# Reassigning the weight hi/lo splitting among the engines, and moving the pair weighting of the final phase to GpSimd

A Trainium2 kernel in raw Bass, reviewed for correctness before it was run.

## The reference

~~~python
import numpy as np
import jax
import jax.numpy as jnp
def _softmax(x, axis=-1):
    return jax.nn.softmax(x, axis=axis)
def _gelu(x):
    return jax.nn.gelu(x, approximate=True)
def _silu(x):
    return jax.nn.silu(x)
def _sigmoid(x):
    return jax.nn.sigmoid(x)
def _layernorm(x, axis=-1, eps=1e-05):
    m = jnp.mean(x, axis=axis, keepdims=True)
    v = jnp.var(x, axis=axis, keepdims=True)
    return (x - m) / jnp.sqrt(v + eps)
def _scatter_add(tgt, idx, src, axis=0):
    return tgt.at[idx].add(src)
def _segment_sum(src, seg, n):
    return jax.ops.segment_sum(src, seg, n)
kernel_name = 'mk_sandwich_d1_jaxref_r8_a56e11'
def setup_inputs(seed: int=0):
    np.random.seed(seed)
    _w = jnp.asarray
    def _L0_attn_setup():
        import jax, jax.numpy as jnp
        import numpy as np
        DIM = 128
        BATCH = 4
        SEQ = 512
        key = jax.random.key(seed)
        ks = jax.random.split(key, 5)
        s = 1.0 / np.sqrt(DIM)
        x = jax.random.normal(ks[0], (BATCH, SEQ, DIM), dtype=jnp.float32)
        W_in = jax.random.uniform(ks[1], (DIM, DIM), jnp.float32, -s, s)
        b_in = jax.random.uniform(ks[2], (DIM,), jnp.float32, -s, s)
        W_out = jax.random.uniform(ks[3], (DIM, DIM), jnp.float32, -s, s)
        b_out = jax.random.uniform(ks[4], (DIM,), jnp.float32, -s, s)
        decay = jnp.float32(0.25)
        mix = jnp.float32(0.5)
        return {'x': x, 'W_in': W_in, 'b_in': b_in, 'W_out': W_out, 'b_out': b_out, 'decay': decay, 'mix': mix}
    _L0_attn_in = _L0_attn_setup()
    def _L0_ffn_setup():
        import jax, jax.numpy as jnp
        import numpy as np
        E = 8
        TOPK = 2
        D = 128
        F = 512
        B, S = (2, 64)
        def _gmm(x, W, expert_onehot):
            return jnp.einsum('te,td,edf->tf', expert_onehot, x, W)
        key = jax.random.key(seed)
        k1, k2, k3, k4, k5 = jax.random.split(key, 5)
        scale_d = 1.0 / np.sqrt(D)
        scale_f = 1.0 / np.sqrt(F)
        return {'inputs': jax.random.normal(k1, (B, S, D), jnp.float32), 'gate_kernel': jax.random.normal(k2, (D, E), jnp.float32) * scale_d, 'w0': jax.random.normal(k3, (E, D, F), jnp.float32) * scale_d, 'w1': jax.random.normal(k4, (E, D, F), jnp.float32) * scale_d, 'wo': jax.random.normal(k5, (E, F, D), jnp.float32) * scale_f}
    _L0_ffn_in = _L0_ffn_setup()
    _d = {'L0_attn_x': _L0_attn_in['x'], 'L0_attn_W_in': _L0_attn_in['W_in'], 'L0_attn_b_in': _L0_attn_in['b_in'], 'L0_attn_W_out': _L0_attn_in['W_out'], 'L0_attn_b_out': _L0_attn_in['b_out'], 'L0_attn_decay': _L0_attn_in['decay'], 'L0_attn_mix': _L0_attn_in['mix'], 'L0_ffn_gate_kernel': _L0_ffn_in['gate_kernel'], 'L0_ffn_w0': _L0_ffn_in['w0'], 'L0_ffn_w1': _L0_ffn_in['w1'], 'L0_ffn_wo': _L0_ffn_in['wo']}
    _x0 = _d['L0_attn_x']
    _d['L0_attn_x'] = jax.random.normal(jax.random.fold_in(jax.random.key(seed), 1), (8, 512, 128), dtype=_x0.dtype)
    del _x0
    return _d
def reference(L0_attn_x, L0_attn_W_in, L0_attn_b_in, L0_attn_W_out, L0_attn_b_out, L0_attn_decay, L0_attn_mix, L0_ffn_gate_kernel, L0_ffn_w0, L0_ffn_w1, L0_ffn_wo):
    def _L0_attn_ref(x, W_in, b_in, W_out, b_out, decay, mix):
        import jax, jax.numpy as jnp
        import numpy as np
        DIM = 128
        BATCH = 4
        SEQ = 512
        shifted = jnp.pad(x, ((0, 0), (1, 0), (0, 0)))[:, :-1]
        inp = mix * x + (1.0 - mix) * shifted
        h = jax.nn.relu(jnp.einsum('bsd,ed->bse', inp, W_in) + b_in)
        def step(state, h_t):
            state = state * decay + h_t
            return (state, state)
        h_t_major = jnp.swapaxes(h, 0, 1)
        _, states = jax.lax.scan(step, jnp.zeros((x.shape[0], x.shape[2]), x.dtype), h_t_major)
        states = jnp.swapaxes(states, 0, 1)
        return jnp.einsum('bsd,ed->bse', states, W_out) + b_out
    def _L0_ffn_ref(inputs, gate_kernel, w0, w1, wo):
        import jax, jax.numpy as jnp
        import numpy as np
        E = 8
        TOPK = 2
        D = 128
        F = 512
        B, S = (2, 64)
        def _gmm(x, W, expert_onehot):
            return jnp.einsum('te,td,edf->tf', expert_onehot, x, W)
        dtype = inputs.dtype
        gate_logits = jnp.einsum('bsd,de->bse', inputs, gate_kernel)
        weights, selected_experts = jax.lax.top_k(gate_logits, TOPK)
        weights = jax.nn.softmax(weights.astype(jnp.float32), axis=-1).astype(dtype)
        inputs_2d = jnp.reshape(inputs, (-1, D))
        flat_sel = jnp.ravel(selected_experts)
        sort_idx = jnp.argsort(flat_sel)
        rep = jnp.repeat(inputs_2d, TOPK, axis=0)
        sorted_hidden = jnp.take(rep, sort_idx, axis=0)
        T = flat_sel.shape[0]
        group_sizes = jnp.zeros((E,), jnp.int32).at[flat_sel].add(1)
        expert_ids = jnp.repeat(jnp.arange(E), group_sizes, total_repeat_length=T)
        onehot = jax.nn.one_hot(expert_ids, E, dtype=dtype)
        layer_1 = _gmm(sorted_hidden, w0, onehot)
        layer_2 = _gmm(sorted_hidden, w1, onehot)
        intermediate = jax.nn.silu(layer_1) * layer_2
        layer_3 = _gmm(intermediate, wo, onehot)
        unsort = jnp.take(layer_3, jnp.argsort(sort_idx), axis=0)
        combined = unsort * jnp.ravel(weights)[:, None]
        out = jnp.sum(combined.reshape(-1, TOPK, D), axis=1)
        return out.reshape(inputs.shape).astype(dtype)
    x = L0_attn_x
    x = x + _layernorm(_L0_attn_ref(_layernorm(x, axis=-1), L0_attn_W_in, L0_attn_b_in, L0_attn_W_out, L0_attn_b_out, L0_attn_decay, L0_attn_mix), axis=-1)
    x = x + _layernorm(_L0_ffn_ref(_layernorm(x, axis=-1), L0_ffn_gate_kernel, L0_ffn_w0, L0_ffn_w1, L0_ffn_wo), axis=-1)
    return x
_drawn_inputs = setup_inputs
def setup_inputs(seed=0):
    import zlib
    import numpy as np
    out = dict(_drawn_inputs(seed))
    spreads = {}
    factors = {}
    for name, (base, spread) in spreads.items():
        noise = np.random.default_rng([zlib.crc32(name.encode()), seed]).standard_normal(out[name].shape)
        drawn = base * np.exp(spread * noise) if base else spread * noise
        out[name] = jnp.asarray(drawn.astype(out[name].dtype))
    for name, factor in factors.items():
        out[name] = (out[name] * factor).astype(out[name].dtype)
    return out
~~~

## The kernel before

This version passed the check below.

Parts that the change does not touch are left out, as marked.

~~~python
from contextlib import ExitStack
import concourse.bass as bass
from concourse import mybir
F32 = mybir.dt.float32
F32R = mybir.dt.float32r
BF16 = mybir.dt.bfloat16
I32 = mybir.dt.int32
U32 = mybir.dt.uint32
ALU = mybir.AluOpType
ACT = mybir.ActivationFunctionType
AX = mybir.AxisListType
P = 128
B, S, D = 8, 512, 128
E, F, K = 8, 512, 2
T = B * S
G = S // P
FC = F // P
EPS = 1e-5
REGION = T + P
ROW = D + 2
UNROLL = 8
TILES = T * K // P + E - 1
LEAD = -TILES % UNROLL
SPARE = TILES - T * K // P
NO_PAIR = 2 * K * T
WCOLS = E * F
W_CHUNKS = WCOLS // D
BIAS_ROWS = 96
Y_SLOTS = 4
def sandwich_kernel(nc, x_in, w_in_in, b_in_in, w_out_in, b_out_in, decay_in, mix_in,
                    gate_in, w0_in, w1_in, wo_in, out):
    ctx = ExitStack()
    with ctx:
        def sb(name, shape, dt=F32):
            return ctx.enter_context(nc.sbuf_tensor("sb_" + name, shape, dt))
        def sem(name):
            return ctx.enter_context(nc.semaphore(name))
        def pair(name, shape, dt=F32):
            return [sb(f"{name}{n}", shape, dt) for n in range(2)]
        expert_rows = nc.dram_tensor("expert_rows", [E * REGION + SPARE * P, ROW], F32)
        pair_rows = nc.dram_tensor("pair_rows", [T * K, D], F32)
# ... lines 42 to 127 left out
        sd4, rs4, nm4 = pair("sd4_", [P, G]), pair("rs4_", [P, G]), pair("nm4_", [P, G])
        bank = [ctx.enter_context(nc.psum_tensor(f"bank{n}", [P, 512], F32)) for n in range(8)]
        p_xn1T, p_hidden, p_attn, p_xn2T, p_gate, p_rank = bank[:6]
        p_xeT, p_l1, p_l2, p_gatedT = bank[:4]
        p_y = bank[4:6]
        s_x = [sem("x_batch0_in"), sem("x_batch1_in"), sem("x_batch2_in"), sem("x_rest_in")]
        s_small, s_bias_in = sem("small_in"), sem("bias_in")
        s_w_in = [sem("w0_in"), sem("w1_in"), sem("wo_in")]
        s_w_hi = [sem("w0_hi"), sem("w1_hi"), sem("wo_hi")]
        s_w_lo, s_w_lo_late = sem("w_lo"), sem("w_lo_late")
        s_pool_const, s_pool_step, s_const = sem("pool_const"), sem("pool_step"), sem("const")
        s_wT_ps, s_wT = sem("wT_ps"), sem("wT")
        s_apart = sem("waited_apart")
        names_a = ("stats1 mv1 sd1 rs1 xn1 xn1T_ps shifted mixed hidden_ps hidden states attn_ps "
                   "nm1 nm3 stats2 mv2 sd2 rs2 nm2 normed2 x1 stats3 mv3 sd3 rs3 xn2 xn2T_ps xn2T gate_ps "
                   "gap top8 choice choice_f onehot taken total rank_ps rank place4 place")
        a = {n: sem("a_" + n) for n in names_a.split()}
        s_sent = [sem("rows_sent_even"), sem("rows_sent_odd")]
        s_count_ps, s_b, s_table, s_pads = sem("count_ps"), sem("b_step"), sem("table"), sem("pads")
        s_exp = sem("exp")
        names_c = "xeT_ps x_hi x_lo l1_ps l2_ps silu gated gatedT_ps g_hi g_lo y_ps y"
        c = {n: sem("c_" + n) for n in names_c.split()}
        s_rows_in = [sem(f"tile_in{n}") for n in range(UNROLL)]
        s_y_sent = [sem(f"y_sent{n}") for n in range(Y_SLOTS)]
        names_d = "m stats mv scaled sd inv rs nm normed out"
        d = {n: sem("d_" + n) for n in names_d.split()}
        s_pairs_in = [sem("pairs_in_even"), sem("pairs_in_odd")]
        s_out = sem("out_written")
        def wait(eng, s, value):
            if not (isinstance(value, int) and value <= 0):
                eng.wait_ge(s, value)
        def wait_apart(eng, s, value):
            eng.wait_ge(s, value).then_inc(s_apart, 1)
        def in_range(n, count):
            return not isinstance(n, int) or 0 <= n < count
        def steps_of(*steps):
            for step, b, n in steps:
                if in_range(b, B):
                    step(b, n)
        def rounds_of_a(eng, a_round):
            for i in (-2, -1, 0, 1):
                a_round(i, i % 2)
# ... lines 170 to 172 left out
            for i in range(B - 2, B + 2):
                a_round(i, i % 2)
        def rounds_of_d(eng, a_round):
            for i in (0, 1, 2):
                a_round(i, i % 2)
# ... lines 178 to 180 left out
            for i in (B - 1, B):
                a_round(i, i % 2)
        def rounds_of_tiles(eng, a_round):
            for r in range(UNROLL - LEAD):
                a_round(0, r)
            with eng.Fori(UNROLL, TILES + LEAD - UNROLL + 1, UNROLL) as base:
                for r in range(-LEAD, UNROLL - LEAD):
                    a_round(base, r)
            for r in range(-LEAD, 3 - LEAD):
                a_round(TILES + LEAD, r)
        def rests(eng, first, end):
            return eng.tensor_tensor(w_parts[:, first:end, 1, :], w_raw_chunks[:, first:end],
                                     w_parts[:, first:end, 0, :].bitcast(F32), ALU.subtract)
        def x_tile(b):
            return lambda j: x[:, bass.ds(b * G + j, 1), :].rearrange("p o d -> p (o d)")
        def m_tile(b):
            return lambda j: pairs_in[:, bass.ds(b, 1), j, 0, :].rearrange("p o d -> p (o d)")
        def tiles_of(t, b):
            return t[:, bass.ds(b * G, G)]
        def pad_experts(eng, first_expert):
            eng.wait_ge(s_b, 2)
            for e in range(first_expert, E, 2):
                first = eng.value_load(pad_start_i[0:1, e:e + 1], min_val=e * REGION,
                                       max_val=e * REGION + T)
                eng.dma_start(expert_rows[bass.ds(first, P), :], pad_row[:]).then_inc(s_pads, 16)
        block = ctx.enter_context(nc.Block())
        @block.sync
        def _(sp):
# ... lines 209 to 217 left out
            for n, w in enumerate((w0_in, w1_in)):
                sp.dma_start(w_raw[:, n * WCOLS:(n + 1) * WCOLS].rearrange(
                    "p (e f) -> p e f", e=E), w.rearrange("e d f -> d e f")
                             ).then_inc(s_w_in[n], 16)
            sp.dma_start(w_raw[:, 2 * WCOLS:].rearrange("p (e c n) -> p e c n", e=E, c=FC),
                         wo_in.rearrange("e (c p) n -> p e c n", p=P)).then_inc(s_w_in[2], 16)
            pad_experts(sp, 0)
            sp.wait_ge(s_table, 1)
            def first_row(t):
                return sp.value_load(tile_row_i[0:1, bass.ds(t, 1)], min_val=0,
                                     max_val=E * REGION + (SPARE - 1) * P)
            def load_tile(first, r):
                sp.dma_start(taken_rows[r][:],
                             expert_rows[bass.ds(first, P), :]).then_inc(s_rows_in[r], 16)
            ahead = [first_row(r) for r in range(4)]
            sp.wait_ge(s_pads, 16 * E)
# ... lines 234 to 247 left out
            def load_pairs(b, par):
                sp.dma_start(pairs_in[:, bass.ds(b, 1)].rearrange("p o j k d -> p (o j k d)"),
                             pairs[bass.ds(b, 1)].rearrange("o p j k d -> (o p) j k d")
                             ).then_inc(s_pairs_in[par], 16)
            for b in (0, 1):
                load_pairs(b, b)
            with sp.Fori(2, B - 1, 2) as b:
                for r in (0, 1):
                    sp.wait_ge(s_pairs_in[r], 8 * b)
                    load_pairs(b + r, r)
            results = out.rearrange("b (j p) d -> b p j d", p=P)
# ... lines 259 to 264 left out
        def _(pool):
# ... lines 266 to 268 left out
            pool.memset(ones_b[:], 1.0)
            pool.memset(pad_row[:], 0.0).then_inc(s_pool_step, 1)
            pool.wait_ge(s_pool_step, 1)
            pool.affine_select(out=ident[:], in_=ident[:], compare_op=ALU.not_equal, fill=1.0,
                               base=0, pattern=[[-1, P]], channel_multiplier=1)
            pool.affine_select(out=before_b[:], in_=before_b[:], compare_op=ALU.is_gt, fill=0.0,
                               base=0, pattern=[[1, P]], channel_multiplier=-1)
            pool.memset(pad_row[:, D:D + 1], float(NO_PAIR))
            pool.iota(expert_i[:], pattern=[[1, E]], base=0, channel_multiplier=0)
            pool.iota(token2_i[:], pattern=[[2 * P, B * G]], base=0, channel_multiplier=2)
            pool.iota(tile_i[:], pattern=[[1, TILES]], base=0,
                      channel_multiplier=0).then_inc(s_pool_const, 1)
            pool.wait_ge(s_pool_const, 1)
            for n in range(SPARE):
                first = E * REGION + n * P
                pool.dma_start(expert_rows[first:first + P, :], pad_row[:]).then_inc(s_sent[1], 16)
            pool.wait_ge(s_w_in[0], 16)
            pool.tensor_copy(w_parts[:, 0:W_CHUNKS, 0, :],
                             w_raw_chunks[:, 0:W_CHUNKS]).then_inc(s_w_hi[0], 1)
            pool.wait_ge(s_w_hi[0], 1)
            rests(pool, 0, W_CHUNKS).then_inc(s_w_lo, 1)
            pool.wait_ge(s_w_hi[1], 1)
            rests(pool, W_CHUNKS, W_CHUNKS + W_CHUNKS // 2).then_inc(s_w_lo, 1)
            def a_round(i, par):
                b = i - 2
                if in_range(b, B):
                    wait_apart(pool, a["place"], b + 1)
                    for j in range(G):
                        for k in range(K):
                            pool.indirect_dma_start(
                                expert_rows[:, :],
                                bass.IndirectOffsetOnAxis(ap=place[par][:, k, j:j + 1], axis=0),
                                row[par][:, j, :], None).then_inc(s_sent[par], 16)
            rounds_of_a(pool, a_round)
            def c_round(base, r):
                t = base + (r - 3)
                if in_range(t, TILES):
                    slot = (r - 3) % Y_SLOTS
                    wait_apart(pool, c["y"], t + 1)
                    pool.indirect_dma_start(
                        pair_rows[:, :], bass.IndirectOffsetOnAxis(ap=y_pair[slot][:, 0:1], axis=0),
                        y_rows[slot][:], None, bounds_check=T * K - 1,
                        oob_is_err=False).then_inc(s_y_sent[slot], 16)
            rounds_of_tiles(pool, c_round)
            def add(b, par):
                pool.wait_ge(d["normed"], b + 1)
                pool.tensor_tensor(tiles_of(x, b), tiles_of(x, b), normed4[par],
                                   ALU.add).then_inc(d["out"], 1)
            with pool.Fori(0, B - 1, 2) as b:
                for r in (0, 1):
                    add(b + r, r)
        @block.scalar
        def _(act):
            for to, of in ((decay, decay_in), (mix, mix_in)):
                act.dma_start(to[:], of.rearrange("(o n) -> o n", o=1).broadcast_to(
                    [P, 1])).then_inc(s_small, 16)
            act.dma_start(w_in[:], w_in_in).then_inc(s_small, 16)
            act.dma_start(w_out[:], w_out_in).then_inc(s_small, 16)
            act.dma_start(b_in[:], b_in_in.rearrange("(p o) -> p o", o=1)).then_inc(s_small, 16)
            act.wait_ge(s_const, 1)
            def root(to, of, name_in, name_out):
# ... lines 330 to 333 left out
                return step
            def normalise(to, of, rs, nm, s_done):
                for j in range(G):
                    last = act.activation(to(j), of(j), ACT.Identity, scale=rs[:, j:j + 1],
                                          bias=nm[:, j:j + 1])
                last.then_inc(s_done, 1)
            root1, root2, root3 = (root(*of) for of in (
                (sd1, mv1, "mv1", "sd1"), (sd2, mv2, "mv2", "sd2"), (sd3, mv3, "mv3", "sd3")))
# ... lines 342 to 365 left out
            def turned(b, n):
                act.wait_ge(a["xn2T_ps"], b + 1)
                act.activation(xn2T[:], p_xn2T[:], ACT.Copy).then_inc(a["xn2T"], 1)
            def a_round(i, par):
                now, one, two, nxt = i, i - 1, i - 2, i + 1
                odd = 1 - par
                steps_of((turned, two, par), (root2, one, odd), (normalise2, one, odd),
                         (normalise1, nxt, odd), (relu, now, par), (root1, i + 2, par),
                         (shift, nxt, odd), (root3, one, odd), (normalise3, one, odd))
            rounds_of_a(act, a_round)
            act.wait_ge(s_w_in[2], 16)
            act.activation(w_parts[:, 2 * W_CHUNKS:, 0, :], w_raw_chunks[:, 2 * W_CHUNKS:],
                           ACT.Copy).then_inc(s_w_hi[2], 1)
            pad_experts(act, 1)
            act.activation(unused[:], eps[:], ACT.Silu)
            def c_round(base, r):
                t = base + r
                if in_range(t, TILES):
                    act.wait_ge(c["xeT_ps"], t + 1)
                    act.activation(x_hi[r % 2][:], p_xeT[:, 0:P], ACT.Copy).then_inc(c["x_hi"], 1)
                t = base + (r - 1)
                if in_range(t, TILES):
                    act.wait_ge(c["l1_ps"], t + 1)
                    act.activation(silu[(r - 1) % 2][:], p_l1[:],
                                   ACT.Silu).then_inc(c["silu"], 1)
                t = base + (r - 2)
                if in_range(t, TILES):
                    act.wait_ge(c["gatedT_ps"], t + 1)
                    act.activation(g_hi[r % 2][:], p_gatedT[:], ACT.Copy).then_inc(c["g_hi"], 1)
            rounds_of_tiles(act, c_round)
            act.wait_ge(a["gap"], B)
            act.activation(weight[:, 1, :], logit_gap[:], ACT.Exp).then_inc(s_exp, 1)
            def d_round(i, par):
                b = i - 1
                if in_range(b, B):
                    wait(act, d["out"], b - 1)
                    act.wait_ge(d["nm"], b + 1)
                    normalise(lambda j: normed4[1 - par][:, j, :],
                              m_tile(b), rs4[1 - par], nm4[1 - par], d["normed"])
                if in_range(i, B):
                    act.wait_ge(d["scaled"], i + 1)
                    act.activation(sd4[par][:], scaled_var[par][:], ACT.Sqrt,
                                   bias=eps[:]).then_inc(d["sd"], 1)
            rounds_of_d(act, d_round)
        @block.vector
        def _(dve):
# ... lines 412 to 415 left out
            def constants():
# ... lines 417 to 422 left out
                dve.tensor_scalar(one_minus_mix[:], mix[:], -1.0, 1.0, ALU.mult,
                                  ALU.add).then_inc(s_const, 1)
                dve.tensor_scalar(decay_row[:].rearrange("p (j n) -> p j n", j=G),
                                  ones_f[:, None, :].broadcast_to([P, G, P]), decay[:], None,
# ... lines 427 to 430 left out
            def split_bias():
# ... lines 432 to 434 left out
                dve.tensor_tensor(b_rest[:], b_rows[:], b_part[0][:],
                                  ALU.subtract).then_inc(s_const, 1)
                dve.wait_ge(s_const, 4)
                dve.tensor_copy(b_part[1][:], b_rest[:]).then_inc(s_const, 1)
                dve.wait_ge(s_const, 5)
                dve.tensor_tensor(b_rest2[:], b_rest[:], b_part[1][:],
                                  ALU.subtract).then_inc(s_const, 1)
                dve.wait_ge(s_const, 6)
                dve.tensor_copy(b_part[2][:], b_rest2[:]).then_inc(s_const, 1)
                dve.wait_ge(s_const, 7)
                for n in range(3):
                    last = dve.tensor_copy(b_parts[32 * n:32 * n + 1, :],
                                           b_part[n][32 * n:32 * n + 1, :])
                last.then_inc(s_const, 1)
            def stats(to, rows, s_stats):
                for j in range(G):
                    last = dve.bn_stats(to[:, j, :], rows(j))
                last.then_inc(s_stats, 1)
            def mean_var(mv, of, b, s_stats, s_mv):
                wait_apart(dve, s_stats, b + 1)
                for j in range(G):
                    last = dve.bn_aggr(mv[:, j, :], of[:, j, :])
                last.then_inc(s_mv, 1)
            def minus_mean_over_sd(nm, mv, rs, b, s_rs, s_nm):
                dve.wait_ge(s_rs, b + 1)
                dve.scalar_tensor_tensor(out=nm[:], in0=mv[:, :, 0], scalar=-1.0, in1=rs[:],
                                         op0=ALU.mult, op1=ALU.mult).then_inc(s_nm, 1)
            norms = {1: (stats1, mv1, sd1, rs1, nm1), 2: (stats2, mv2, sd2, rs2, nm2),
                     3: (stats3, mv3, sd3, rs3, nm3)}
# ... lines 464 to 467 left out
            def rs_step(k):
                def step(b, n):
                    dve.wait_ge(a[f"sd{k}"], b + 1)
                    dve.reciprocal(norms[k][3][n][:], norms[k][2][n][:]).then_inc(a[f"rs{k}"], 1)
                return step
            def nm_step(k):
# ... lines 474 to 490 left out
            def mix_rows(b, n):
                dve.wait_ge(a["shifted"], b + 1)
                dve.scalar_tensor_tensor(out=mixed, in0=p_xn1T[:], scalar=mix[:], in1=shifted,
                                         op0=ALU.mult, op1=ALU.add).then_inc(a["mixed"], 1)
            def scan(b, n):
                if isinstance(b, int) and b == 0:
                    split_bias()
                dve.wait_ge(a["hidden"], b + 1)
                dve.tensor_tensor_scan(states[:], decay_row[:], hidden, 0.0, ALU.mult,
                                       ALU.add).then_inc(a["states"], 1)
            def residual(b, n):
                dve.wait_ge(a["normed2"], b + 1)
                dve.tensor_tensor(tiles_of(x, b), tiles_of(x, b), normed2[:],
                                  ALU.add).then_inc(a["x1"], 1)
            logits = p_gate[:, 0:G * E].rearrange("p (j e) -> p j e", j=G)
            def top(b, n):
                wait_apart(dve, a["gate_ps"], b + 1)
                for j in range(G):
                    last = dve.max(top8[n][:, j, :], logits[:, j, :])
                last.then_inc(a["top8"], 1)
            def top_experts(b, n):
                wait_apart(dve, a["top8"], b + 1)
                for j in range(G):
                    last = dve.max_index(choice8[n][:, j, :], top8[n][:, j, :], logits[:, j, :])
                last.then_inc(a["choice"], 1)
                dve.tensor_tensor(logit_gap[:, bass.ds(b * G, G)], top8[n][:, :, 1],
                                  top8[n][:, :, 0], ALU.subtract).then_inc(a["gap"], 1)
            def choices(b, n):
                dve.wait_ge(a["choice"], b + 1)
# ... lines 520 to 530 left out
            def taken_by(b, n):
                dve.wait_ge(a["onehot"], b + 1)
                dve.tensor_tensor(taken[n][:, 0:G, :], onehot[n][:, 0], onehot[n][:, 1],
                                  ALU.add).then_inc(a["taken"], 1)
            def taken_so_far(b, n):
                dve.wait_ge(a["taken"], b + 1)
                with nc.allow_low_precision("whole numbers up to 32"):
                    dve.tensor_reduce(taken[1 - n][:, G, :],
                                      taken[n][:].rearrange("p j e -> p e j"), axis=AX.X,
                                      op=ALU.add).then_inc(a["total"], 1)
            def rank(b, n):
                dve.wait_ge(a["rank_ps"], b + 1)
                dve.tensor_tensor(rank_f[n][:],
                                  p_rank[:, 0:G * E].rearrange("p (j e) -> p j e", j=G),
                                  region_f[:, None, :].broadcast_to([P, G, E]),
                                  ALU.add).then_inc(a["rank"], 1)
            def chosen_rank(b, n):
                dve.wait_ge(a["rank"], b + 1)
                for k in range(K):
                    last = dve.tensor_tensor(place4[n][:, k], onehot[n][:, k], rank_f[n][:],
                                             ALU.mult)
                last.then_inc(a["place4"], 1)
            def places(b, n):
                dve.wait_ge(a["place4"], b + 1)
                with nc.allow_low_precision("whole numbers below 2 ** 24"):
                    dve.tensor_reduce(place[n][:], place4[n][:], axis=AX.X,
                                      op=ALU.add).then_inc(a["place"], 1)
            def a_round(i, par):
                now, one, two, nx2 = i, i - 1, i - 2, i + 2
                odd = 1 - par
                steps_of((sums2, one, odd), (means2, one, odd), (mix_rows, now, par),
                         (inverse2, one, odd), (offset2, one, odd), (sums1, nx2, par),
                         (top, two, par), (means1, nx2, par), (top_experts, two, par),
                         (residual, one, odd), (choices, two, par), (one_hot, two, par),
                         (taken_by, two, par), (sums3, one, odd), (taken_so_far, two, par),
                         (scan, now, par), (means3, one, odd), (inverse1, nx2, par),
                         (rank, two, par), (inverse3, one, odd), (offset1, nx2, par))
                if isinstance(i, int) and i == -2:
                    constants()
                steps_of((offset3, one, odd), (chosen_rank, two, par), (places, two, par))
                if isinstance(i, int) and i == 1:
                    part = slice(W_CHUNKS, 2 * W_CHUNKS)
                    dve.wait_ge(s_w_in[1], 16)
                    dve.tensor_copy(w_parts[:, part, 0, :],
                                    w_raw_chunks[:, part]).then_inc(s_w_hi[1], 1)
            rounds_of_a(dve, a_round)
            steps = [0]
            def step(ins):
                steps[0] += 1
                ins.then_inc(s_b, 1)
                dve.wait_ge(s_b, steps[0])
            dve.wait_ge(s_count_ps, 1)
            dve.tensor_tensor(pad_start_i[:], p_rank[:, 0:E], region_f[:], ALU.add)
            step(dve.tensor_scalar(count_i[:], p_rank[:, 0:E], float(P - 1), None, ALU.add))
            step(dve.tensor_scalar(tiles_i[:], count_i[:], P.bit_length() - 1, None,
                                   ALU.arith_shift_right))
            step(dve.tensor_copy(tiles_f[:], tiles_i[:]))
            step(dve.tensor_tensor_scan(ends[:], ones_f[:, 0:E], tiles_f[:], 0.0, ALU.mult,
                                        ALU.add))
            dve.tensor_scalar(skip[:], tiles_f[:], -float(P), float(REGION), ALU.mult, ALU.add)
            step(dve.tensor_tensor(past[:], tile_f[:, :, None].broadcast_to([P, TILES, E]),
                                   ends[:, None, :].broadcast_to([P, TILES, E]), ALU.is_ge))
            dve.tensor_reduce(tile_expert[:], past[:], axis=AX.X, op=ALU.add)
            step(dve.tensor_tensor(past_skip[:], past[:],
                                   skip[:, None, :].broadcast_to([P, TILES, E]), ALU.mult))
            step(dve.tensor_reduce(tile_row[:], past_skip[:], axis=AX.X, op=ALU.add))
            dve.tensor_scalar(tile_chunk_i[:], tile_expert[:], float(E - 1), float(FC), ALU.min,
                              ALU.mult)
            dve.scalar_tensor_tensor(out=tile_row_i[:], in0=tile_f[:], scalar=float(P),
                                     in1=tile_row[:], op0=ALU.mult,
                                     op1=ALU.add).then_inc(s_table, 1)
            rests(dve, W_CHUNKS + W_CHUNKS // 2, 2 * W_CHUNKS).then_inc(s_w_lo_late, 1)
            dve.wait_ge(s_w_hi[2], 1)
            rests(dve, 2 * W_CHUNKS, 3 * W_CHUNKS).then_inc(s_w_lo_late, 1)
            def c_round(base, r):
                t = base + r
                if in_range(t, TILES):
                    dve.wait_ge(c["x_hi"], t + 1)
                    dve.tensor_tensor(x_lo[r % 2][:], p_xeT[:, 0:P], x_hi[r % 2][:].bitcast(F32),
                                      ALU.subtract).then_inc(c["x_lo"], 1)
                t = base + (r - 1)
                if in_range(t, TILES):
                    dve.wait_ge(c["silu"], t + 1)
                    dve.wait_ge(c["l2_ps"], t + 1)
                    dve.tensor_tensor(gated[(r - 1) % 2][:], p_l2[:], silu[(r - 1) % 2][:],
                                      ALU.mult).then_inc(c["gated"], 1)
                t = base + (r - 2)
                if in_range(t, TILES):
                    dve.wait_ge(c["g_hi"], t + 1)
                    dve.tensor_tensor(g_lo[r % 2][:], p_gatedT[:], g_hi[r % 2][:].bitcast(F32),
                                      ALU.subtract).then_inc(c["g_lo"], 1)
                t = base + (r - 3)
                if in_range(t, TILES):
# ... lines 624 to 633 left out
                    dve.tensor_reduce(y_rows[slot][:],
                                      half[:, 0:2 * D].rearrange("p (h d) -> p d h", h=2),
                                      axis=AX.X, op=ALU.add).then_inc(c["y"], 1)
            rounds_of_tiles(dve, c_round)
            dve.wait_ge(s_exp, 1)
            step(dve.tensor_scalar(denom[:], weight[:, 1, :], 1.0, None, ALU.add))
            step(dve.reciprocal(weight[:, 0, :], denom[:]))
            step(dve.tensor_tensor(weight0_square[:], weight[:, 0, :], weight[:, 0, :], ALU.mult))
            def d_round(i, par):
                one, p1 = i - 1, 1 - par
                def weigh(js):
                    for j in js:
                        last = dve.scalar_tensor_tensor(
                            out=m_tile(i)(j), in0=pairs_in[:, bass.ds(i, 1), j, 1, :].rearrange(
                                "p o d -> p (o d)"),
                            scalar=weight[:, 1, bass.ds(i * G + j, 1)], in1=m_tile(i)(j),
                            op0=ALU.mult, op1=ALU.add)
                    return last
                if in_range(i, B):
                    dve.wait_ge(s_pairs_in[par], 8 * (i - par) + 16)
                    weigh(range(0, G // 2))
                if in_range(one, B):
                    dve.wait_ge(d["sd"], one + 1)
                    dve.reciprocal(inv4[p1][:], sd4[p1][:]).then_inc(d["inv"], 1)
                if in_range(i, B):
                    weigh(range(G // 2, G - 1))
                if in_range(one, B):
                    dve.wait_ge(d["inv"], one + 1)
                    dve.tensor_tensor(rs4[p1][:], inv4[p1][:], weight[:, 0, bass.ds(one * G, G)],
                                      ALU.mult).then_inc(d["rs"], 1)
                if in_range(i, B):
                    weigh(range(G - 1, G)).then_inc(d["m"], 1)
                if in_range(one, B):
                    minus_mean_over_sd(nm4[p1], mv4[p1], rs4[p1], one, d["rs"], d["nm"])
                if in_range(i, B):
                    wait_apart(dve, d["m"], i + 1)
                    stats(stats4[par], m_tile(i), d["stats"])
                    mean_var(mv4[par], stats4[par], i, d["stats"], d["mv"])
                if in_range(i, B):
                    dve.wait_ge(d["mv"], i + 1)
                    dve.tensor_tensor(scaled_var[par][:], mv4[par][:, :, 1],
                                      weight0_square[:, bass.ds(i * G, G)],
                                      ALU.mult).then_inc(d["scaled"], 1)
            rounds_of_d(dve, d_round)
        @block.tensor
        def _(pe):
# ... lines 680 to 683 left out
            def turn1(b, n):
                pe.wait_ge(a["xn1"], b + 1)
                for j in range(G):
                    last = pe.transpose(p_xn1T[:, j * P:(j + 1) * P], xn1[:, j, :], ident[:])
                last.then_inc(a["xn1T_ps"], 1)
            def times_w_in(b, n):
                if isinstance(b, int) and b == 0:
# ... lines 691 to 694 left out
            def times_w_out(b, n):
# ... lines 696 to 701 left out
                for j in range(G):
                    last = pe.matmul(p_attn[:, j * D:(j + 1) * D], states[:, j * P:(j + 1) * P],
                                     w_outT[:], start=False, stop=(j == G - 1))
                last.then_inc(a["attn_ps"], 1)
            def turn2(b, n):
                pe.wait_ge(a["xn2"], b + 1)
                for j in range(G):
                    last = pe.transpose(p_xn2T[:, j * P:(j + 1) * P], row[n][:, j, 0:D], ident[:])
                last.then_inc(a["xn2T_ps"], 1)
            def times_gate(b, n):
                pe.wait_ge(a["xn2T"], b + 1)
                for j in range(G):
                    last = pe.matmul(p_gate[:, j * E:(j + 1) * E], xn2T[:, j * P:(j + 1) * P],
                                     gate[:], start=True, stop=True)
                last.then_inc(a["gate_ps"], 1)
            def ranks(b, n):
                pe.wait_ge(a["total"], b + 1)
# ... lines 719 to 746 left out
            def c_round(base, r):
                first = 0 if isinstance(base, int) and base == 0 else -LEAD
                t = base + r
                if in_range(t, TILES + 1):
                    wait(pe, c["x_lo"], t)
                if in_range(t, TILES):
                    pe.wait_ge(s_rows_in[r % UNROLL],
                               (16 // UNROLL) * base + 16 * (r // UNROLL + 1))
                    pe.transpose(p_xeT[:, 0:P], taken_rows[r % UNROLL][:, 0:D],
                                 ident[:]).then_inc(c["xeT_ps"], 1)
                t = base + (r - 1)
                if in_range(t, TILES):
                    if isinstance(t, int) and t == 0:
                        pe.wait_ge(s_w_lo, 2)
                        pe.wait_ge(s_w_lo_late, 1)
                    if r == first:
                        chunks[r] = chunk_of(t)
                    n = (r - 1) % 2
                    wait(pe, c["silu"], t)
                    layer(p_l1[:], x_hi[n][:], x_lo[n][:], chunks[r]).then_inc(c["l1_ps"], 1)
                    wait(pe, c["gated"], t)
                    layer(p_l2[:], x_hi[n][:], x_lo[n][:],
                          chunks[r] + W_CHUNKS).then_inc(c["l2_ps"], 1)
                if r + 1 < UNROLL - LEAD and in_range(base + r, TILES):
                    chunks[r + 1] = chunk_of(base + r)
                if in_range(base + (r - 3), TILES):
                    chunk = chunks[r - 2] if r >= first + 2 else chunk_of(base + (r - 3))
                t = base + (r - 2)
                if in_range(t, TILES + 1):
                    wait(pe, c["g_lo"], t)
                if in_range(t, TILES):
                    if isinstance(t, int) and t == TILES - 1:
                        pe.wait_ge(c["gated"], TILES)
                    for n in range(FC):
                        last = pe.transpose(p_gatedT[:, n * P:(n + 1) * P],
                                            gated[r % 2][:, n * P:(n + 1) * P], ident[:])
                    last.then_inc(c["gatedT_ps"], 1)
                t = base + (r - 3)
                if in_range(t, TILES):
                    if isinstance(t, int) and t == 0:
                        pe.wait_ge(s_w_lo_late, 2)
                    to = p_y[(r - 3) % 2]
                    for n in range(FC):
                        wo = w_parts[:, bass.ds(chunk + (2 * W_CHUNKS + n), 1), :, :]
                        of = slice(n * P, (n + 1) * P)
                        pe.matmul(to[:, 0:2 * D], g_hi[(r - 3) % 2][:, of],
                                  wo.rearrange("p o t d -> p (o t d)"), start=(n == 0),
                                  stop=False)
                        last = pe.matmul(to[:, 0:D], g_lo[(r - 3) % 2][:, of],
                                         wo[:, :, 0, :].rearrange("p o d -> p (o d)"),
                                         start=False, stop=(n == FC - 1))
                    last.then_inc(c["y_ps"], 1)
            rounds_of_tiles(pe, c_round)
_INS = ["L0_attn_x", "L0_attn_W_in", "L0_attn_b_in", "L0_attn_W_out", "L0_attn_b_out",
        "L0_attn_decay", "L0_attn_mix", "L0_ffn_gate_kernel", "L0_ffn_w0", "L0_ffn_w1",
        "L0_ffn_wo"]
def kernel(**inputs):
# ... lines 804 to 809 left out
    for name in _INS:
        array = np.ascontiguousarray(inputs[name]).reshape(np.shape(inputs[name]) or (1,))
        arrays["in_" + name] = array
        args.append(nc.dram_tensor("in_" + name, array.shape, _mybir.dt.from_np(array.dtype),
                                   kind="ExternalInput").ap())
    out = nc.dram_tensor("out_dram", (B, S, D), F32, kind="ExternalOutput").ap()
# ... lines 816 to 819 left out
~~~

## The change

The change rebalances work between engines. Each of the three expert weight tensors gets one engine for its rounded high part (VectorE for w0, ScalarE for w1 and wo) and one for its remainder (GpSimd for w0, VectorE for w1 and wo), with one semaphore per tensor. In the last phase GpSimd multiplies the second expert's rows by the softmax ratio, running three batches ahead. VectorE then needs a single whole-batch add where it had four fused multiply-adds.

~~~diff
--- before.py
+++ after.py
@@ -133,9 +133,9 @@
         s_x = [sem("x_batch0_in"), sem("x_batch1_in"), sem("x_batch2_in"), sem("x_rest_in")]
         s_small, s_bias_in = sem("small_in"), sem("bias_in")
         s_w_in = [sem("w0_in"), sem("w1_in"), sem("wo_in")]
         s_w_hi = [sem("w0_hi"), sem("w1_hi"), sem("wo_hi")]
-        s_w_lo, s_w_lo_late = sem("w_lo"), sem("w_lo_late")
+        s_w_lo = [sem("w0_lo"), sem("w1_lo"), sem("wo_lo")]
         s_pool_const, s_pool_step, s_const = sem("pool_const"), sem("pool_step"), sem("const")
         s_wT_ps, s_wT = sem("wT_ps"), sem("wT")
         s_apart = sem("waited_apart")
         names_a = ("stats1 mv1 sd1 rs1 xn1 xn1T_ps shifted mixed hidden_ps hidden states attn_ps "
@@ -148,9 +148,9 @@
         names_c = "xeT_ps x_hi x_lo l1_ps l2_ps silu gated gatedT_ps g_hi g_lo y_ps y"
         c = {n: sem("c_" + n) for n in names_c.split()}
         s_rows_in = [sem(f"tile_in{n}") for n in range(UNROLL)]
         s_y_sent = [sem(f"y_sent{n}") for n in range(Y_SLOTS)]
-        names_d = "m stats mv scaled sd inv rs nm normed out"
+        names_d = "weighed m stats mv scaled sd inv rs nm normed out"
         d = {n: sem("d_" + n) for n in names_d.split()}
         s_pairs_in = [sem("pairs_in_even"), sem("pairs_in_odd")]
         s_out = sem("out_written")
         def wait(eng, s, value):
@@ -187,13 +187,17 @@
                 for r in range(-LEAD, UNROLL - LEAD):
                     a_round(base, r)
             for r in range(-LEAD, 3 - LEAD):
                 a_round(TILES + LEAD, r)
-        def rests(eng, first, end):
-            return eng.tensor_tensor(w_parts[:, first:end, 1, :], w_raw_chunks[:, first:end],
-                                     w_parts[:, first:end, 0, :].bitcast(F32), ALU.subtract)
+        def chunks_of(n):
+            return slice(n * W_CHUNKS, (n + 1) * W_CHUNKS)
+        def subtract_hi(eng, n):
+            return eng.tensor_tensor(w_parts[:, chunks_of(n), 1, :], w_raw_chunks[:, chunks_of(n)],
+                                     w_parts[:, chunks_of(n), 0, :].bitcast(F32), ALU.subtract)
         def x_tile(b):
             return lambda j: x[:, bass.ds(b * G + j, 1), :].rearrange("p o d -> p (o d)")
+        def y_of(b, k):
+            return pairs_in[:, bass.ds(b, 1), :, k, :].rearrange("p o j d -> p (o j) d")
         def m_tile(b):
             return lambda j: pairs_in[:, bass.ds(b, 1), j, 0, :].rearrange("p o d -> p (o d)")
         def tiles_of(t, b):
             return t[:, bass.ds(b * G, G)]
@@ -281,15 +285,10 @@
             pool.wait_ge(s_pool_const, 1)
             for n in range(SPARE):
                 first = E * REGION + n * P
                 pool.dma_start(expert_rows[first:first + P, :], pad_row[:]).then_inc(s_sent[1], 16)
-            pool.wait_ge(s_w_in[0], 16)
-            pool.tensor_copy(w_parts[:, 0:W_CHUNKS, 0, :],
-                             w_raw_chunks[:, 0:W_CHUNKS]).then_inc(s_w_hi[0], 1)
             pool.wait_ge(s_w_hi[0], 1)
-            rests(pool, 0, W_CHUNKS).then_inc(s_w_lo, 1)
-            pool.wait_ge(s_w_hi[1], 1)
-            rests(pool, W_CHUNKS, W_CHUNKS + W_CHUNKS // 2).then_inc(s_w_lo, 1)
+            subtract_hi(pool, 0).then_inc(s_w_lo[0], 1)
             def a_round(i, par):
                 b = i - 2
                 if in_range(b, B):
                     wait_apart(pool, a["place"], b + 1)
@@ -309,15 +308,28 @@
                         pair_rows[:, :], bass.IndirectOffsetOnAxis(ap=y_pair[slot][:, 0:1], axis=0),
                         y_rows[slot][:], None, bounds_check=T * K - 1,
                         oob_is_err=False).then_inc(s_y_sent[slot], 16)
             rounds_of_tiles(pool, c_round)
+            pool.wait_ge(s_exp, 1)
+            def weigh(b, par):
+                pool.wait_ge(s_pairs_in[par], 8 * (b - par) + 16)
+                rows = y_of(b, 1)
+                pool.tensor_tensor(rows, rows, weight[:, 1, bass.ds(b * G, G), None].broadcast_to(
+                    [P, G, D]), ALU.mult).then_inc(d["weighed"], 1)
             def add(b, par):
                 pool.wait_ge(d["normed"], b + 1)
                 pool.tensor_tensor(tiles_of(x, b), tiles_of(x, b), normed4[par],
                                    ALU.add).then_inc(d["out"], 1)
-            with pool.Fori(0, B - 1, 2) as b:
+            for b in (0, 1, 2):
+                weigh(b, b % 2)
+            with pool.Fori(0, B - 4, 2) as b:
                 for r in (0, 1):
                     add(b + r, r)
+                    weigh(b + (r + 3), 1 - r)
+            for b in range(B - 4, B):
+                add(b, b % 2)
+                if b + 3 < B:
+                    weigh(b + 3, (b + 3) % 2)
         @block.scalar
         def _(act):
             for to, of in ((decay, decay_in), (mix, mix_in)):
                 act.dma_start(to[:], of.rearrange("(o n) -> o n", o=1).broadcast_to(
@@ -372,11 +384,12 @@
                 steps_of((turned, two, par), (root2, one, odd), (normalise2, one, odd),
                          (normalise1, nxt, odd), (relu, now, par), (root1, i + 2, par),
                          (shift, nxt, odd), (root3, one, odd), (normalise3, one, odd))
             rounds_of_a(act, a_round)
-            act.wait_ge(s_w_in[2], 16)
-            act.activation(w_parts[:, 2 * W_CHUNKS:, 0, :], w_raw_chunks[:, 2 * W_CHUNKS:],
-                           ACT.Copy).then_inc(s_w_hi[2], 1)
+            for n in (1, 2):
+                act.wait_ge(s_w_in[n], 16)
+                act.activation(w_parts[:, chunks_of(n), 0, :], w_raw_chunks[:, chunks_of(n)],
+                               ACT.Copy).then_inc(s_w_hi[n], 1)
             pad_experts(act, 1)
             act.activation(unused[:], eps[:], ACT.Silu)
             def c_round(base, r):
                 t = base + r
@@ -568,12 +581,11 @@
                 if isinstance(i, int) and i == -2:
                     constants()
                 steps_of((offset3, one, odd), (chosen_rank, two, par), (places, two, par))
                 if isinstance(i, int) and i == 1:
-                    part = slice(W_CHUNKS, 2 * W_CHUNKS)
-                    dve.wait_ge(s_w_in[1], 16)
-                    dve.tensor_copy(w_parts[:, part, 0, :],
-                                    w_raw_chunks[:, part]).then_inc(s_w_hi[1], 1)
+                    dve.wait_ge(s_w_in[0], 16)
+                    dve.tensor_copy(w_parts[:, chunks_of(0), 0, :],
+                                    w_raw_chunks[:, chunks_of(0)]).then_inc(s_w_hi[0], 1)
             rounds_of_a(dve, a_round)
             steps = [0]
             def step(ins):
                 steps[0] += 1
@@ -598,11 +610,11 @@
                               ALU.mult)
             dve.scalar_tensor_tensor(out=tile_row_i[:], in0=tile_f[:], scalar=float(P),
                                      in1=tile_row[:], op0=ALU.mult,
                                      op1=ALU.add).then_inc(s_table, 1)
-            rests(dve, W_CHUNKS + W_CHUNKS // 2, 2 * W_CHUNKS).then_inc(s_w_lo_late, 1)
-            dve.wait_ge(s_w_hi[2], 1)
-            rests(dve, 2 * W_CHUNKS, 3 * W_CHUNKS).then_inc(s_w_lo_late, 1)
+            for n in (1, 2):
+                dve.wait_ge(s_w_hi[n], 1)
+                subtract_hi(dve, n).then_inc(s_w_lo[n], 1)
             def c_round(base, r):
                 t = base + r
                 if in_range(t, TILES):
                     dve.wait_ge(c["x_hi"], t + 1)
@@ -640,31 +652,18 @@
             step(dve.reciprocal(weight[:, 0, :], denom[:]))
             step(dve.tensor_tensor(weight0_square[:], weight[:, 0, :], weight[:, 0, :], ALU.mult))
             def d_round(i, par):
                 one, p1 = i - 1, 1 - par
-                def weigh(js):
-                    for j in js:
-                        last = dve.scalar_tensor_tensor(
-                            out=m_tile(i)(j), in0=pairs_in[:, bass.ds(i, 1), j, 1, :].rearrange(
-                                "p o d -> p (o d)"),
-                            scalar=weight[:, 1, bass.ds(i * G + j, 1)], in1=m_tile(i)(j),
-                            op0=ALU.mult, op1=ALU.add)
-                    return last
                 if in_range(i, B):
-                    dve.wait_ge(s_pairs_in[par], 8 * (i - par) + 16)
-                    weigh(range(0, G // 2))
+                    dve.wait_ge(d["weighed"], i + 1)
+                    dve.tensor_tensor(y_of(i, 0), y_of(i, 0), y_of(i, 1),
+                                      ALU.add).then_inc(d["m"], 1)
                 if in_range(one, B):
                     dve.wait_ge(d["sd"], one + 1)
                     dve.reciprocal(inv4[p1][:], sd4[p1][:]).then_inc(d["inv"], 1)
-                if in_range(i, B):
-                    weigh(range(G // 2, G - 1))
-                if in_range(one, B):
                     dve.wait_ge(d["inv"], one + 1)
                     dve.tensor_tensor(rs4[p1][:], inv4[p1][:], weight[:, 0, bass.ds(one * G, G)],
                                       ALU.mult).then_inc(d["rs"], 1)
-                if in_range(i, B):
-                    weigh(range(G - 1, G)).then_inc(d["m"], 1)
-                if in_range(one, B):
                     minus_mean_over_sd(nm4[p1], mv4[p1], rs4[p1], one, d["rs"], d["nm"])
                 if in_range(i, B):
                     wait_apart(dve, d["m"], i + 1)
                     stats(stats4[par], m_tile(i), d["stats"])
@@ -756,10 +755,10 @@
                                  ident[:]).then_inc(c["xeT_ps"], 1)
                 t = base + (r - 1)
                 if in_range(t, TILES):
                     if isinstance(t, int) and t == 0:
-                        pe.wait_ge(s_w_lo, 2)
-                        pe.wait_ge(s_w_lo_late, 1)
+                        pe.wait_ge(s_w_lo[0], 1)
+                        pe.wait_ge(s_w_lo[1], 1)
                     if r == first:
                         chunks[r] = chunk_of(t)
                     n = (r - 1) % 2
                     wait(pe, c["silu"], t)
@@ -783,9 +782,9 @@
                     last.then_inc(c["gatedT_ps"], 1)
                 t = base + (r - 3)
                 if in_range(t, TILES):
                     if isinstance(t, int) and t == 0:
-                        pe.wait_ge(s_w_lo_late, 2)
+                        pe.wait_ge(s_w_lo[2], 1)
                     to = p_y[(r - 3) % 2]
                     for n in range(FC):
                         wo = w_parts[:, bass.ds(chunk + (2 * W_CHUNKS + n), 1), :, :]
                         of = slice(n * P, (n + 1) * P)
~~~

## The check

The check is the build for the chip, then a run in the instruction-level simulator with its race detector on. The run must end, and the outputs must be finite and agree with the reference within bounds. The ways it can end:

A. it passes
B. a data race: two accesses to the same memory (SBUF, PSUM or DRAM) that nothing orders, a PSUM bank conflict among them
C. a semaphore race: a wait that different increments can meet, or an increment or clear that is not ordered with a wait and can change what the wait sees
D. deadlock or hang: instructions wait on each other for ever, whether the build finds the cycle, the simulator stops, or the run times out
E. NaN or inf turns up in an output or on the way
F. wrong values: finite, but they differ from the reference by more than the check allows
G. a read of memory that was never written or still holds another tile's data, or an access out of bounds
H. the build refuses the kernel: no space, an operand or instruction that the hardware rules do not allow, or a check of the builder such as low-precision accumulation
I. the chip stops the program with an error

## The review, before the run

**Weight split, w0.** VectorE copies the high part at static round `i == 1`, after `dve.wait_ge(s_w_in[0], 16)`. GpSimd subtracts after `pool.wait_ge(s_w_hi[0], 1)`, which also covers the DMA into `w_raw`.
- GpSimd now blocks on VectorE's round 1 before its scatters. VectorE's first `places` is for batch `i - 2 = 0`, in round 2, so rounds -2 to 1 need nothing from those scatters.
- The old code blocked at the same point through `s_w_hi[1]`. No cycle.

**Weight split, w1 and wo.** ScalarE waits `s_w_in[n]`, copies and increments `s_w_hi[n]`. VectorE waits `s_w_hi[n]` and subtracts into `s_w_lo[n]`.
- ScalarE does this after its phase A rounds and before `pad_experts(act, 1)`. It waits only on DMAs there.
- PE waits `s_w_lo[0]` and `s_w_lo[1]` before the first layer, and `s_w_lo[2]` before the first output product. Each gets exactly one increment.
- High parts reach PE through the chain hi, lo, PE. PE reading w0 and w1 while VectorE writes wo's remainder touches different chunks, as before.
- Every engine and dtype pairing used here, including float32r output from VectorE, ScalarE and GpSimd, already occurred in the passing version.
- No region of `w_parts` is written earlier relative to phase A than before, so scratch sharing it would not be newly exposed.

**Phase D, GpSimd counts.** The prologue weighs 0, 1, 2. `Fori(0, B - 4, 2)` runs b = 0 and 2: add 0, weigh 3, add 1, weigh 4, add 2, weigh 5, add 3, weigh 6. The tail does add 4, weigh 7, add 5, 6, 7. That is eight of each, in order, so `weighed >= i + 1` is exact. The largest index in the loop is 2 + 4 = 6.

**Parity.** `weigh(b + (r + 3), 1 - r)` gives odd batches parity 1 and even batches parity 0. Batch 3 waits 8·2+16 = 32, the second odd load. Batch 4 waits 48, the third even load. SP waits `8 * b` before reusing each parity's semaphore, so no other load can meet these waits.

**Deadlock.** VectorE round 3 needs weigh 3, which follows add 0. Add 0 needs `normed` 1 from ScalarE round 1, which needs `nm` 1 from VectorE round 1. Of the weighs, that round needs only 0 and 1. ScalarE's `out >= b - 1` needs add b-2, which GpSimd issues after weigh b; that weigh itself waits only on SP's loads and `s_exp`, and from batch 3 on it also stands behind add b-3. The chain always moves back in batch number.

**Phase D races.**
- GpSimd writes `y_of(b, 1)` in place, and VectorE reads it after `d["weighed"]`.
- VectorE no longer waits `s_pairs_in`, but GpSimd did before the increment, so the `k = 0` rows are covered too.
- VectorE's same-engine chain stays fenced: `m` before `bn_stats`, `inv` before `rs4`, `rs` before `nm4`. The VectorE page of the Trainium skill says a same-engine read-after-write needs this.
- `rs4` and `nm4` reuse is still guarded by the `sd` wait, since ScalarE's `sd` for a batch follows its normalise of the previous one.
- GpSimd reads `weight[:, 1]` after `s_exp`. VectorE's reciprocal writes `weight[:, 0]`, different bytes.
- `pairs_in` holds all eight batches, so nothing there is reused in flight.

**Shapes.** In `y_of`, the o stride is G·K·D = 1024 and j is 4 × 256 = 1024, so `(o j)` merges. The operands are [128, 4, 128]. All inputs start at partition 0 and GpSimd touches no PSUM.

**Numerics.** y0 + e·y1 is the same expression in two instructions.

**Least trusted place.** `weight[:, 1, bass.ds(b * G, G), None].broadcast_to(...)` combines an integer, a run-time slice and a trailing new axis. Each form appears separately in the passing kernel, and the result [P, G, 1] broadcasts correctly. Two extra semaphores leave the total near 106 of the 256 on the core, of which some are reserved.

Chances: A 90%, B 3%, C 1%, D 2%, E 0.5%, F 1%, G 0.5%, H 1.5%, I 0.5%.

Forecast: A

## The result

The version passed the check.

## Which parts matter

Each of these was run through the same check:

- the change without its part at lines 313 to 378 (from `def add(b, par):`) of the kernel before: deadlocked ("DeadlockException: Deadlock detected! / simulate(): machine quiescent with 21 timeline(s) still parked — deadlock: /   core 0 I-1285: parked on SemWait { wait: SyncWait { sync_type: semaphore, id: 168, ant_name: Some("c_xeT_ps"), wait_mode: sem_ge_imm, wait_value: Some(2), wait_reg: None }, receive_overhead_ns: 8 }")

## Why

The version passed the build, the simulator run and the race detector. One run with a part left out also exists, and it bears directly on the weight hand-off.

**Weight hand-off, and the run that tests it.** `T * K // P` is 64, so `TILES` is 71 and `LEAD` is 1. The part left out spans two edits: GpSimd's last loop with its `weigh` calls, and ScalarE's `for n in (1, 2):` copy.

Without that part ScalarE splits only wo, so nothing increments `s_w_hi[1]`. VectorE's old w1 copy has already become the w0 copy.

In code order:
- VectorE stands at `dve.wait_ge(s_w_hi[n], 1)` with n = 1, before its `rounds_of_tiles`.
- PE has issued tile 0's transpose in round 0. In round 1 it stands at `wait(pe, c["x_lo"], t)` with t = 1, before tile 1's transpose.
- ScalarE has copied tile 0's `x_hi`. In round 1 it stands at `act.wait_ge(c["xeT_ps"], t + 1)`, which needs 2.

So ScalarE waits for PE, PE waits for VectorE, and VectorE waits for an increment that does not exist. The printed wait, `c_xeT_ps` with `wait_value: Some(2)`, fits this exactly. The other 20 parked timelines are not printed, so the VectorE and PE positions are read from the code.

In the full version ScalarE supplies that increment after phase A, having waited since phase A only on `s_w_in[n]`. Each of `s_w_lo[0]`, `s_w_lo[1]` and `s_w_lo[2]` then gets one increment, and PE waits for 1 on each.

**The w0 split.** VectorE waits `s_w_in[0]` and copies in its static round `i == 1`. GpSimd subtracts after `pool.wait_ge(s_w_hi[0], 1)`, ahead of its scatters. VectorE's first `places` comes in round 2, so its rounds up to 1 need nothing from those scatters. Had the copy stood after all of phase A, a cycle through GpSimd's late scatters would have had to be ruled out afresh (not run).

**Phase D counts.** GpSimd weighs 0, 1, 2. Its loop over b = 0 and 2 weighs 3 to 6, and the tail weighs 7 once, under `if b + 3 < B`. That is eight increments of `d["weighed"]` in batch order, against VectorE's `dve.wait_ge(d["weighed"], i + 1)`. One `weigh` too few would park VectorE in its last batch (not run).

**Load parity.** `weigh(b + (r + 3), 1 - r)` gives batch 3 parity 1, so it waits for 8·2 + 16 = 32 on the odd semaphore, which is the second odd load. Passing `r` instead would make batch 3 wait for 40 on the even semaphore, which does not order it after its own load (not run).

**Shared bytes in phase D.** VectorE dropped its own `s_pairs_in` wait. GpSimd passes that wait before it increments `weighed`, and one load brings both rows of each pair, so VectorE's read of `y_of(i, 0)` is covered. VectorE waits `d["m"]` before `stats` reads the sum. GpSimd reads `weight[:, 1]` after `pool.wait_ge(s_exp, 1)`, while VectorE's reciprocal writes only `weight[:, 0, :]`.

**No cycle in phase D.** VectorE's round 3 needs weigh 3, which follows add 0. Add 0 needs `normed` of batch 0, whose `nm` comes from VectorE's round 1. Of the weighs, that round needs only 0 and 1; its `sd` of batch 0 comes from ScalarE's round 0.

**What is not settled.** The run with the part left out stopped at tile 1, long before phase D. It shows that the w1 copy is needed and says nothing about the `weigh` loop. That the `weigh` calls are needed rests on the counts above; that a lead of three batches is safe rests on the counts and on the pass. No timing is shown.

## On a chip

The pass says nothing about speed: by the SBUF page of the Trainium skill, a VectorE instruction with two SBUF inputs, such as the new whole-batch add, contends with a GpSimd instruction that reads SBUF, such as `weigh`, and the later one blocks. That costs time and not values. Whether the float32r rounding on the chip matches the simulator's is shown by nothing here.

## The review in hindsight

The forecast of A was right. Two steps decided it.

The first was the per-tensor chain: "ScalarE waits `s_w_in[n]`, copies and increments `s_w_hi[n]`. VectorE waits `s_w_hi[n]` and subtracts into `s_w_lo[n]`." The run with the part left out breaks exactly that chain at n = 1 and deadlocks at tile 1, so the review had named the link that carries the weight.

The second was counting GpSimd's prologue, loop and tail to eight weighs and eight adds, with the parity worked out for batches 3 and 4. Together with the backward trace from VectorE's round 3 to weighs 0 and 1, it closed the hang that a three-batch lead invites. No run tests that half separately.

The place named as least trusted, the broadcast operand built from an integer, a run-time slice and a new axis, was accepted by the build and gave right values. No real flaw shows in the argument.

## What to carry to other kernels

When a producer moves to another engine, list for every semaphore the instructions that still increment it, and check that each wait's value can be met in an order all engines can reach. Here, leaving out ScalarE's w1 copy left `s_w_hi[1]` with no incrementer, and the tool named a different semaphore, two engines further along the chain. Follow a reported wait back through the engines until a wait is found that nothing can meet, or until the waits close into a cycle.
